# A change to a kernel

A Trainium2 kernel in Tile for eight cores. Each change is traced through the code before it is run; then its result is given, and at the end why.

## The inputs

The reference program's inputs, by name, type and shape, before any split over the cores:

~~~text
x: bfloat16 [2708, 256]
adj: bfloat16 [2708, 2708]
L0_gnn_gat_W: bfloat16 [3, 256, 256]
L0_gnn_gat_a: bfloat16 [3, 512, 1]
L0_gnn_edge_Wih: bfloat16 [768, 256]
L0_gnn_edge_Whh: bfloat16 [768, 256]
L0_gnn_edge_bih: bfloat16 [768]
L0_gnn_edge_bhh: bfloat16 [768]
L0_gnn_node_Wih: bfloat16 [768, 256]
L0_gnn_node_Whh: bfloat16 [768, 256]
L0_gnn_node_bih: bfloat16 [768]
L0_gnn_node_bhh: bfloat16 [768]
L1_gnn_W: bfloat16 [256, 256]
L1_gnn_a_src: bfloat16 [4, 64]
L1_gnn_a_dst: bfloat16 [4, 64]
L1_gnn_bias: bfloat16 [256]
~~~

## The kernel

This version passes the check below. Parts that the changes do not touch are left out, as marked.

~~~python
import numpy as np
import ml_dtypes
import concourse.bass as bass
from concourse import mybir
F32 = mybir.dt.float32
BF = mybir.dt.bfloat16
ALU = mybir.AluOpType
AF = mybir.ActivationFunctionType
AX = mybir.AxisListType
ET = mybir.EngineType
N, H = 2708, 256
R, S, SP, P = 8, 339, 352, 115
TO = (0, 112, 224)
TW = (112, 112, 115)
GROUPS = [list(range(8))]
START = [338 * r + r // 2 for r in range(R)]
TINY = 1e-37
CSH = 40.0
DELTA = 1e-30
BIG = 1e38
PC = 264
def input_shard_spec():
    return {}
def kdim(r, t):
    return 114 if (r % 2 == 0 and t == 2) else TW[t]
def ov(ap):
    (rs, _), inner = ap.ap[0], ap.ap[1]
    return bass.AP(ap.tensor, ap.offset, [[rs, P], [112 * rs, 3], list(inner)])
def kernel(tc, ins, outs):
# ... lines 30 to 32 left out
    x, adj, out = ins["x"], ins["adj"], outs[0]
# ... lines 34 to 43 left out
    def manual(*more):
        return tc.manual_schedule(engines={ET.PE, ET.DVE, ET.Activation} | set(more))
    ms = manual()
    with tc.sbuf_pool(name="sb", bufs=1) as sb:
        ident = sb.tile([128, 128], BF, name="ident")
        nc.sync.dma_start(out=ident[:], in_=eye_d[:, :])
        h_own = sb.tile([P, 3, H], BF, name="h_own")
        nc.sync.dma_start(out=h_own[:], in_=ov(x[bass.ds(start, S), :]))
        own = sb.tile([128, 8], F32, name="own")
        nc.gpsimd.dma_start(out=own[:], in_=own_d[bass.ds(pid, 1), :, :].rearrange("a p r -> (a p) r"))
        ga = sb.tile([128, 3, H], BF, name="ga")
        nc.gpsimd.dma_start(out=ga[:], in_=ins["L0_gnn_gat_a"].rearrange("k o u -> k (o u)")[:, 0:256].partition_broadcast(128))
        A = sb.tile([P, 3, R, S], BF, name="A", tag="A")
        hA = sb.tile([P, R, 3, H], BF, name="hA", tag="hA")
        gW = sb.tile([128, 3, 2, H], BF, name="gW")
        def load_A(r):
            nc.sync.dma_start(out=A[:, :, r, :], in_=ov(adj[bass.ds(start, S), START[r]:START[r] + S]))
        def load_h(r):
            nc.sync.dma_start(out=hA[:, r, :, :], in_=ov(x[START[r]:START[r] + S, :]))
# ... lines 63 to 70 left out
        Aown = sb.tile([P, 3, P], BF, name="Aown")
        for t in range(3):
            nc.gpsimd.dma_start(out=Aown[:, t, :], in_=adj[bass.ds(start + TO[t], P), bass.ds(start + TO[t], P)])
        Wn = {nm: sb.tile([128, 6, H], BF, name="n_" + nm, tag="n_" + nm) for nm in ("edge_Whh", "edge_Wih", "node_Whh", "node_Wih")}
        bcol = sb.tile([128, 4, 6], BF, name="bcol")
        for i, nm in enumerate(("edge_bih", "edge_bhh", "node_bih", "node_bhh")):
            nc.gpsimd.dma_start(out=bcol[:, i, :], in_=ins["L0_gnn_" + nm].rearrange("(b p) -> p b", p=128))
        W1 = sb.tile([128, 2, 256], BF, name="W1")
        nc.gpsimd.dma_start(out=W1[:], in_=ins["L1_gnn_W"].rearrange("(b p) o -> p b o", p=128))
        a1 = sb.tile([128, 2, 256], BF, name="a1")
        nc.gpsimd.dma_start(out=a1[:, 0, :], in_=ins["L1_gnn_a_src"].rearrange("h c -> (h c)").partition_broadcast(128))
        nc.gpsimd.dma_start(out=a1[:, 1, :], in_=ins["L1_gnn_a_dst"].rearrange("h c -> (h c)").partition_broadcast(128))
        sel = sb.tile([P + 1, 128], BF, name="sel")
        nc.gpsimd.dma_start(out=sel[:], in_=sel_d[:, :])
        b1 = sb.tile([128, 256], BF, name="b1")
        nc.gpsimd.dma_start(out=b1[:], in_=ins["L1_gnn_bias"][:].partition_broadcast(128))
        ones = sb.tile([128, 128], BF, name="ones")
        AT = sb.tile([P, R, 3, SP], BF, name="AT", tag="AT")
        PT = sb.tile([P, R, 3, SP], BF, name="PT", tag="PT")
        nc.gpsimd.memset(ones[:], 1.0)
        with tc.psum_pool(name="ps", bufs=2) as ps, ms:
            hT = sb.tile([128, 2, S + 1], BF, name="hT")
            Dm = sb.tile([P, R, P], BF, name="Dm")
            csh = sb.tile([128, 1], F32, name="csh")
            wz = sb.tile([128, 512], BF, name="wz")
            nc.vector.memset(wz[:], 1.0)
            def warm(n, tag="misc", bufs=1, cols=512):
                w_ps = ps.tile([128, 512], F32, tag=tag, bufs=bufs, name="w_ps")
                for _ in range(n):
                    nc.tensor.matmul(w_ps[:, 0:cols], wz[:, 0:128], wz[:, 0:cols], start=True, stop=True)
            warm(8)
            tp = ps.tile([128, 2, 512], BF, tag="tp")
# ... lines 103 to 112 left out
            def at_pe(r):
                tpa = ps.tile([P, 3, 340], BF, tag="tp", name="tpa")
                for tj in range(3):
                    for t in range(3):
                        nc.tensor.transpose(tpa[:, tj, TO[t]:TO[t] + TW[t]], A[0:TW[t], t, r, TO[tj]:TO[tj] + P], ident[0:TW[t], 0:TW[t]])
                if r in (3, 6):
                    nc.vector.tensor_copy(out=AT[:, r, :, 0:S], in_=tpa[:, :, 0:S])
                else:
                    nc.scalar.copy(out=AT[:, r, :, 0:S], in_=tpa[:, :, 0:S])
            def at_diag(r):
                v = AT[:, r, :, :]
                blk = bass.AP(v.tensor, v.offset, [list(v.ap[0]), [SP + 112, 3], [1, P]])
                nc.vector.tensor_tensor(out=blk, in0=blk, in1=Dm[:, r, :].unsqueeze(1).to_broadcast([P, 3, P]), op=ALU.mult)
            def at_mask(r):
                nc.vector.tensor_scalar(out=PT[:, r, :, 0:340], in0=AT[:, r, :, 0:340], scalar1=0.0, scalar2=None, op0=ALU.is_gt)
            ns_ps = [ps.tile([128, S], F32, tag="acc", name="ns_ps") for _ in range(2)]
            def ns_mm(r):
                for fb in range(2):
                    for tj in range(3):
                        K = kdim(r, tj)
                        nc.tensor.matmul(ns_ps[fb][:], hA[0:K, r, tj, fb * 128:(fb + 1) * 128], AT[0:K, r, tj, 0:S],
                                         start=(r == 0 and tj == 0), stop=(r == R - 1 and tj == 2))
            wa = sb.tile([128, 2, 3], F32, name="wa")
            wap = sb.tile([128, 256], F32, name="wap")
            wab = sb.tile([128, 2, 6], BF, name="wab")
            U = sb.tile([P, R, 18], BF, name="U")
            usend = sb.tile([P, 3, 6], BF, name="usend")
            ulo = sb.tile([P, 3, 3], F32, name="ulo")
            uf = sb.tile([P, 3, 3], F32, name="uf")
            dd = sb.tile([P, 3, P], BF, name="dd")
            deH = sb.tile([128, S + 1], BF, name="deH")
# ... lines 144 to 160 left out
            u_ps = ps.tile([P, 3, 6], F32, tag="misc", bufs=1)
# ... lines 162 to 173 left out
            with tc.collective(replica_groups=GROUPS, shared_outs=[U[:]], sems=1) as cc:
                (recv,) = cc.sems
                inc = cc.remote_dma_broadcast_einops(U[:], usend[:].rearrange("p t c -> p (t c)"), remote_sem=recv, repeat="R p f -> S p R f")
                cc.wait_inc(recv, inc, acquire=[U[:]])
            for nm, w in Wn.items():
                nc.vector.memset(w[:, 0, 0:2], 0.0)
                nc.sync.dma_start(out=w[:], in_=ins["L0_gnn_" + nm].rearrange("(b p) f -> p b f", p=128))
            for r in range(4, R):
# ... lines 182 to 186 left out
                if r == 5:
                    deB_ps = ps.tile([128, S], F32, tag="misc", bufs=1)
# ... lines 189 to 192 left out
            ns_mm(R - 1)
            e_ps = ps.tile([128, 3, 6], F32, tag="misc", bufs=1)
            first = True
            for r in range(R):
                for tj in range(3):
                    K = kdim(r, tj)
# ... lines 199 to 202 left out
            elo = sb.tile([P, 3, 3], F32, name="elo")
            nc.vector.tensor_copy(out=elo[:], in_=e_ps[0:P, :, 3:6])
            ef = sb.tile([P, 3, 3], F32, name="ef")
            nc.vector.tensor_tensor(out=ef[:], in0=e_ps[0:P, :, 0:3], in1=elo[:], op=ALU.add)
            esend = sb.tile([P, 9], F32, name="esend")
            nc.vector.scalar_tensor_tensor(out=esend[:].rearrange("p (t c) -> p t c", t=3), in0=ef[:], scalar=0.2, in1=ef[:], op0=ALU.mult, op1=ALU.max)
            E = sb.tile([P, R, 9], F32, name="E")
            with tc.collective(replica_groups=GROUPS, shared_outs=[E[:]], sems=1) as cc:
                (recv,) = cc.sems
                inc = cc.remote_dma_broadcast_einops(E[:], esend[:], remote_sem=recv, repeat="R p f -> S p R f")
                cc.wait_inc(recv, inc, acquire=[E[:]])
            nsT = sb.tile([128, 2, S + 1], BF, name="nsT")
            nc.scalar.copy(out=nsT[:, 0, 0:S], in_=ns_ps[0][:])
            nc.vector.tensor_copy(out=nsT[:, 1, 0:S], in_=ns_ps[1][:])
            bh = sb.tile([128, 2, 4], F32, name="bh")
            bnh = sb.tile([128, 2, 2], F32, name="bnh")
            bni = sb.tile([128, 2, 2], F32, name="bni")
# ... lines 220 to 224 left out
            gg = sb.tile([128, 2, S + 1], BF, name="gg")
            nc.vector.tensor_tensor(out=gg[:, :, 0:S], in0=hT[:, :, 0:S], in1=deH[:, 0:S].unsqueeze(1).to_broadcast([128, 2, S]), op=ALU.mult)
            hg = sb.tile([128, 2, S + 1], BF, name="hg")
            nc.vector.scalar_tensor_tensor(out=hg[:, :, 0:S], in0=gg[:, :, 0:S], scalar=2.0, in1=hT[:, :, 0:S], op0=ALU.mult, op1=ALU.add)
            WT = {}
            def mk_wt(nm, eng):
                wt = sb.tile([128, 2, 768], BF, name="t_" + nm, tag="t_" + nm)
                for fb in range(2):
                    tpw = ps.tile([128, 768], BF, tag="gr", bufs=3, name="tpw")
                    for ob in range(6):
                        nc.tensor.transpose(tpw[:, ob * 128:(ob + 1) * 128], Wn[nm][:, ob, fb * 128:(fb + 1) * 128], ident[:])
                    if eng[fb]:
                        nc.vector.tensor_copy(out=wt[:, fb, :], in_=tpw[:])
                    else:
                        nc.scalar.copy(out=wt[:, fb, :], in_=tpw[:])
                WT[nm] = wt
            def hn_half(g):
                nm = ("edge_Whh", "node_Whh")[g]
                hnh = sb.tile([128, 2, S + 1], BF, name="hnh%d" % g)
                for fb in range(2):
                    a = ps.tile([128, S], F32, tag="tp", name="a")
                    for kb in range(2):
                        nc.tensor.matmul(a[:], WT[nm][:, kb, 512 + fb * 128:512 + (fb + 1) * 128], hT[:, kb, 0:S], start=(kb == 0), stop=(kb == 1))
                    nc.scalar.activation(out=hnh[:, fb, 0:S], in_=a[:], func=AF.Identity, scale=0.5, bias=bnh[:, g, fb:fb + 1])
                return hnh
            class Gru:
                def __init__(self, g, hnh, base2, out, pre_tags, inn_tag):
                    self.g, self.hnh, self.base2, self.out = g, hnh, base2, out
                    self.Wi, self.Wh = WT[("edge_Wih", "node_Wih")[g]], WT[("edge_Whh", "node_Whh")[g]]
                    self.th = sb.tile([128, 4, S + 1], BF, tag="th", name="th")
                    self.pt, self.it = pre_tags, inn_tag
                    self.blk, self.inn_ps, self.n, self.al, self.be = {}, {}, {}, {}, {}
                def pre(self, ob):
                    tag, nb = self.pt[ob]
                    a = ps.tile([128, S], F32, tag=tag, bufs=nb, name="a")
                    for kb in range(2):
                        nc.tensor.matmul(a[:], self.Wh[:, kb, ob * 128:(ob + 1) * 128], hT[:, kb, 0:S], start=(kb == 0), stop=False)
                    self.blk[ob] = a
                def fin(self, ob, xT):
                    a = self.blk[ob]
                    for kb in range(2):
                        nc.tensor.matmul(a[:], self.Wi[:, kb, ob * 128:(ob + 1) * 128], xT[kb], start=False, stop=(kb == 1))
                    nc.scalar.activation(out=self.th[:, ob, 0:S], in_=a[:], func=AF.Tanh, scale=0.5, bias=bh[:, self.g, ob:ob + 1])
                def inn(self, fb, xT):
                    a = ps.tile([128, S], F32, tag=self.it, name="inn")
                    nc.tensor.matmul(a[:], ident[:], self.hnh[:, fb, 0:S], start=True, stop=False)
                    for kb in range(2):
                        nc.tensor.matmul(a[:], self.Wi[:, kb, 512 + fb * 128:512 + (fb + 1) * 128], xT[kb], start=False, stop=False)
                    self.inn_ps[fb] = a
                def tt(self, fb):
                    q = sb.tile([128, S + 1], BF, tag="q", bufs=2, name="q")
                    nc.vector.tensor_tensor(out=q[:, 0:S], in0=self.th[:, fb, 0:S], in1=self.hnh[:, fb, 0:S], op=ALU.mult)
                    self.n[fb] = q
                def tn(self, fb):
                    nc.tensor.matmul(self.inn_ps[fb][:], ident[:], self.n[fb][:, 0:S], start=False, stop=True)
                    n = sb.tile([128, S + 1], BF, tag="n", bufs=2, name="n")
                    nc.scalar.activation(out=n[:, 0:S], in_=self.inn_ps[fb][:], func=AF.Tanh, bias=bni[:, self.g, fb:fb + 1])
                    self.n[fb] = n
                def zparts(self, fb):
                    z = self.th[:, 2 + fb, 0:S]
                    b_ = sb.tile([128, S + 1], BF, tag="be", bufs=2, name="be")
                    nc.vector.tensor_tensor(out=b_[:, 0:S], in0=z, in1=deH[:, 0:S], op=ALU.mult)
                    a_ = sb.tile([128, S + 1], BF, tag="al", bufs=2, name="al")
                    nc.vector.tensor_tensor(out=a_[:, 0:S], in0=z, in1=gg[:, fb, 0:S], op=ALU.mult)
                    nc.vector.tensor_tensor(out=b_[:, 0:S], in0=deH[:, 0:S], in1=b_[:, 0:S], op=ALU.subtract)
                    self.al[fb], self.be[fb] = a_, b_
                def nparts(self, fb):
                    m = sb.tile([128, S + 1], BF, tag="m", bufs=2, name="m")
                    nc.vector.tensor_tensor(out=m[:, 0:S], in0=self.n[fb][:, 0:S], in1=self.be[fb][:, 0:S], op=ALU.mult)
                    self.n[fb] = m
                def zz(self, fb):
                    z = self.th[:, 2 + fb, 0:S]
                    b_ = sb.tile([128, S + 1], BF, tag="be", bufs=2, name="be")
                    nc.vector.tensor_tensor(out=b_[:, 0:S], in0=z, in1=deH[:, 0:S], op=ALU.mult)
                    a_ = sb.tile([128, S + 1], BF, tag="al", bufs=2, name="al")
                    nc.vector.tensor_tensor(out=a_[:, 0:S], in0=z, in1=gg[:, fb, 0:S], op=ALU.mult)
                    nc.vector.tensor_tensor(out=b_[:, 0:S], in0=deH[:, 0:S], in1=b_[:, 0:S], op=ALU.subtract)
                    nc.vector.tensor_tensor(out=a_[:, 0:S], in0=a_[:, 0:S], in1=self.base2[:, fb, 0:S], op=ALU.add)
                    self.al[fb], self.be[fb] = a_, b_
                def yy(self, fb):
                    m = sb.tile([128, S + 1], BF, tag="m", bufs=2, name="m")
                    nc.vector.tensor_tensor(out=m[:, 0:S], in0=self.n[fb][:, 0:S], in1=self.be[fb][:, 0:S], op=ALU.mult)
                    nc.vector.tensor_tensor(out=self.out[:, fb, 0:S], in0=m[:, 0:S], in1=self.al[fb][:, 0:S], op=ALU.add)
            mk_wt("edge_Whh", (0, 1))
            mk_wt("edge_Wih", (0, 1))
            mk_wt("node_Whh", (0, 1))
            mk_wt("node_Wih", (0, 1))
            pf = sb.tile([P, R, 9], F32, name="pf")
            nc.scalar.activation(out=pf[:], in_=E[:], func=AF.Exp, bias=csh[0:P, :])
            pb = sb.tile([P, R, 9], BF, name="pb")
            nc.vector.tensor_copy(out=pb[:], in_=pf[:])
            Ac = sb.tile([P, R, 3, SP], BF, name="Ac", tag="A")
            nc.vector.memset(Ac[:, :, :, 0:2], 0.0)
            for r in range(R):
                nc.sync.dma_start(out=Ac[:, r, :, 0:S], in_=ov(adj[START[r]:START[r] + S, bass.ds(start, S)]))
            hps_ = {}
            def mk_hp(k, r0, r1, eng=nc.vector):
                if k not in hps_:
                    hps_[k] = sb.tile([P, R, 3, 256], BF, tag=("hpA", "hpB", "hpA")[k], name="hp%d" % k)
                for r in range(r0, r1):
                    for tj in range(3):
                        eng.tensor_scalar(out=hps_[k][:, r, tj, :], in0=hA[:, r, tj, :], scalar1=pf[:, r, tj * 3 + k:tj * 3 + k + 1], scalar2=None, op0=ALU.mult)
            dg = sb.tile([P, 3, 3, P], BF, name="dg", tag="OUTX")
            rB = sb.tile([128, 3, S + 1], F32, name="rB")
            def mk_dg(k):
                nc.vector.tensor_tensor(out=dg[:, k, :, :], in0=ident[0:P, 0:P].unsqueeze(1).to_broadcast([P, 3, P]),
                                        in1=rden[:, :, k:k + 1].to_broadcast([P, 3, P]), op=ALU.mult)
            def mk_rB(k):
                a = ps.tile([128, S], F32, tag="gr", bufs=3, name="a")
                for t in range(3):
                    nc.tensor.matmul(a[:, TO[t]:TO[t] + TW[t]], ones[0:TW[t], :], dg[0:TW[t], k, t, 0:TW[t]], start=True, stop=True, skip_group_check=True)
                nc.scalar.copy(out=rB[:, k, 0:S], in_=a[:])
            ZT = {}
            def z_mm(k, fb, r0=0, r1=R):
                if r0 == 0:
                    ZT[k, fb] = ps.tile([128, S], F32, tag="acc", name="z_ps")
                for r in range(r0, r1):
                    for tj in range(3):
                        K = kdim(r, tj)
                        nc.tensor.matmul(ZT[k, fb][:], hps_[k][0:K, r, tj, fb * 128:(fb + 1) * 128], AT[0:K, r, tj, 0:S],
                                         start=(r == 0 and tj == 0), stop=(r == R - 1 and tj == 2))
            def z_ev(k, fb):
                z = sb.tile([128, S + 1], BF, tag="ZT", bufs=4, name="ZT")
                nc.vector.tensor_tensor(out=z[:, 0:S], in0=ZT[k, fb][:], in1=rB[:, k, 0:S], op=ALU.mult)
                ZT[k, fb] = z
            es_ps = []
            def es_mm(k, fb):
                if not es_ps:
                    es_ps.extend(ps.tile([128, S], F32, tag="gr", bufs=3, name="es_ps") for _ in range(2))
                for ob in range(2):
                    nc.tensor.matmul(es_ps[ob][:], gW[:, k, fb, ob * 128:(ob + 1) * 128], ZT[k, fb][:, 0:S],
                                     start=(k == 0 and fb == 0), stop=(k == 2 and fb == 1))
            mk_hp(0, 0, 2)
            mk_hp(0, 6, R, nc.gpsimd)
            hnh0 = hn_half(0)
            hnh1 = hn_half(1)
            den_ps = ps.tile([128, 3, 3], F32, tag="misc", bufs=1)
            first = True
            for r in range(R):
                for tj in range(3):
                    K = kdim(r, tj)
# ... lines 366 to 369 left out
            rden = sb.tile([P, 3, 3], F32, name="rden")
            mk_hp(0, 2, 3)
            base2 = sb.tile([128, 2, S + 1], BF, name="base2")
            nx = [nsT[:, 0, 0:S], nsT[:, 1, 0:S]]
            g0 = Gru(0, hnh0, hg, base2, [("gr", 3)] * 4, "tp")
            for ob in range(3):
                g0.pre(ob)
            g0.fin(0, nx)
            g0.fin(1, nx)
            g0.inn(0, nx)
            g0.pre(3)
            g0.inn(1, nx)
            nc.vector.tensor_scalar(out=rden[:], in0=den_ps[0:P, :, :], scalar1=3.0, scalar2=TINY, op0=ALU.mult, op1=ALU.max)
            g0.tt(0)
            nc.vector.reciprocal(out=rden[:], in_=rden[:])
            g0.tt(1)
            z_mm(0, 0, 0, 3)
            g0.fin(2, nx)
            g0.fin(3, nx)
            mk_hp(0, 3, 5)
            g0.tn(0)
            g0.tn(1)
            z_mm(0, 0, 3, 5)
            mk_hp(0, 5, 6)
            mk_dg(0)
            z_mm(0, 0, 5, R)
            g0.zz(0)
            g0.yy(0)
            mk_dg(1)
            mk_dg(2)
            g0.zz(1)
            g0.yy(1)
            mk_rB(0)
            mk_rB(1)
            mk_rB(2)
            cm_ps = ps.tile([128, 256], F32, tag="misc", bufs=1, name="cm_ps")
            avg = sb.tile([128, 128], BF, name="avg")
            nc.gpsimd.memset(avg[:], 1.0 / 256)
            for fb in range(2):
                nc.tensor.matmul(cm_ps[:], avg[:], W1[:, fb, :], start=(fb == 0), stop=(fb == 1))
            z_ev(0, 0)
            mk_hp(1, 0, 5)
            z_mm(0, 1)
            mk_hp(1, 5, R)
            z_ev(0, 1)
            z_mm(1, 0)
            es_mm(0, 0)
            es_mm(0, 1)
            mk_hp(2, 0, 4)
            z_ev(1, 0)
            mk_hp(2, 4, R)
            z_mm(1, 1)
            Wc = sb.tile([128, 2, 268], BF, name="Wc")
            for fb in range(2):
                nc.vector.tensor_tensor(out=Wc[:, fb, 0:256], in0=W1[:, fb, :], in1=cm_ps[:], op=ALU.subtract)
            ws = sb.tile([128, 2, 8], F32, name="ws")
            for fb in range(2):
                for sd in range(2):
                    for hd in range(4):
                        nc.vector.scalar_tensor_tensor(
                            out=wap[:, 0:64], in0=Wc[:, fb, hd * 64:(hd + 1) * 64], scalar=1.0, in1=a1[:, sd, hd * 64:(hd + 1) * 64],
                            op0=ALU.mult, op1=ALU.mult, accum_out=ws[:, fb, sd * 4 + hd:sd * 4 + hd + 1])
            wcs = Wc[:, :, 256:264].rearrange("p b (h u) -> p b h u", u=2)
            nc.vector.tensor_copy(out=wcs[:, :, :, 0:1], in_=ws[:, :, 0:4].unsqueeze(3))
            nc.vector.tensor_scalar(out=wcs[:, :, :, 1:2], in0=ws[:, :, 0:4].unsqueeze(3), scalar1=-0.8, scalar2=None, op0=ALU.mult)
            nc.vector.tensor_scalar(out=Wc[:, :, 264:268], in0=ws[:, :, 4:8], scalar1=0.8, scalar2=None, op0=ALU.mult)
            z_ev(1, 1)
# ... lines 437 to 439 left out
            nm_ = sb.tile([P + 1, R, 3, SP], BF, name="nm_", tag="hpB")
            nc.vector.memset(Ac[:, :, :, S:SP], 0.0)
            def masks(r0, r1):
                for r in range(r0, r1):
                    eng = nc.gpsimd if r in (2, 3, 5, 6, 7) else nc.vector
                    eng.tensor_scalar(out=nm_[0:P, r, :, 0:340], in0=Ac[:, r, :, 0:340], scalar1=0.5, scalar2=-BIG, op0=ALU.is_le, op1=ALU.mult)
                    nc.vector.tensor_scalar(out=Ac[:, r, :, 0:340], in0=Ac[:, r, :, 0:340], scalar1=0.5, scalar2=None, op0=ALU.is_gt)
            masks(0, 2)
# ... lines 448 to 450 left out
            masks(2, 6)
            z_ev(2, 1)
            masks(6, R)
# ... lines 454 to 457 left out
            esT = sb.tile([128, 2, S + 1], BF, name="esT")
# ... lines 459 to 472 left out
            def y_part(src, fb, first=False, last=False):
                if first:
                    hps.extend(ps.tile([P, 268], F32, tag="gr", bufs=3, name="hps") for _ in range(3))
                    ya = ps.tile([P, 2, 256], F32, tag="tp", name="ya")
                    yb = ps.tile([P, 256], F32, tag="tp", name="yb")
                    yns.extend([ya[:, 0, :], ya[:, 1, :], yb[:]])
                for t in range(3):
                    w = src[:, TO[t]:TO[t] + P]
                    nc.tensor.matmul(yns[t][:, fb * 128:(fb + 1) * 128], w, ident[:], start=(first and t != 1), stop=last, skip_group_check=True)
                    nc.tensor.matmul(hps[t][:], w, Wc[:, fb, :], start=first, stop=last)
# ... lines 483 to 492 left out
            mhalf = sb.tile([P, 1], F32, name="mhalf")
            nc.gpsimd.memset(mhalf[:], -0.5)
            def ln_stats(srcs):
                sts = [sb.tile([P, 6], F32, tag="st", bufs=3, name="st") for _ in srcs]
                mvs = [sb.tile([P, 2], F32, tag="mv", bufs=3, name="mv") for _ in srcs]
                rss = [sb.tile([P, 1], F32, tag="rs", bufs=3, name="rs") for _ in srcs]
                ves = [sb.tile([P, 1], F32, tag="ve", bufs=3, name="ve") for _ in srcs]
                def stage(i, k):
                    if k == 0:
                        nc.vector.bn_stats(out=sts[i][:], in_=srcs[i])
                    elif k == 1:
                        nc.vector.bn_aggr(out=mvs[i][:], in_=sts[i][:])
                    else:
                        nc.vector.tensor_scalar(out=ves[i][:], in0=mvs[i][:, 1:2], scalar1=1e-5, scalar2=None, op0=ALU.add)
                        nc.gpsimd.tensor_tensor(out=rss[i][:], in0=ves[i][:], in1=mhalf[:], op=ALU.pow)
# ... lines 508 to 512 left out
            csend = sb.tile([128, 2, 2], F32, name="csend")
            pay = [sb.tile([P, 4, 66], BF, name="pay%d" % t) for t in range(3)]
            HP = [sb.tile([P, R, PC], BF, name="HP%d" % t, tag=("n_edge_Wih", "n_edge_Whh", "n_node_Wih")[t]) for t in range(3)]
            CS = sb.tile([128, R, 4], F32, name="CS")
            b4b = sb.tile([P, 3, 4], BF, name="b4b")
            b4 = sb.tile([P, 3, 4], F32, name="b4")
            x1b = sb.tile([P, 3, 256], BF, name="x1b")
            nmr = sb.tile([P, 3], F32, name="nmr")
            dgb = sb.tile([P, 3, 4, P], BF, name="dgb", tag="hpA")
            Bt_ps = [ps.tile([128, S], F32, tag=("acc", "acc", "misc", "gr")[hd], bufs=(2, 2, 1, 3)[hd], name="Bt_ps") for hd in range(4)]
            with tc.collective(replica_groups=GROUPS, shared_outs=[h_[:] for h_ in HP] + [CS[:]], sems=4) as cc:
                incs = []
                for t in range(3):
# ... lines 526 to 528 left out
                    ff = sb.tile([P, 4], F32, tag="ff", bufs=3, name="ff")
# ... lines 530 to 532 left out
                    nc.vector.scalar_tensor_tensor(out=nmr[:, t:t + 1], in0=mv[:, 0:1], scalar=-1.0, in1=rs[:], op0=ALU.mult, op1=ALU.mult)
                    incs.append(cc.remote_dma_broadcast_einops(HP[t][:], pay[t][:].rearrange("p h c -> p (h c)"), remote_sem=cc.sems[t], repeat="R p f -> S p R f"))
                for t in range(3):
                    nc.vector.tensor_copy(out=b4[:, t, :], in_=b4b[:, t, :])
                for t in range(3):
                    nc.vector.tensor_tensor(out=dgb[:, t, 0:2, :], in0=ident[0:P, 0:P].unsqueeze(1).to_broadcast([P, 2, P]),
                                            in1=b4b[:, t, 0:2].unsqueeze(2).to_broadcast([P, 2, P]), op=ALU.mult)
                    for hd in range(2, 4):
                        nc.scalar.mul(out=dgb[:, t, hd, :], in_=ident[0:P, 0:P], mul=b4[:, t, hd:hd + 1])
# ... lines 542 to 545 left out
                Bn = sb.tile([P, 2, 340], BF, name="Bn")
                Bt = sb.tile([P, 2, 340], BF, name="Bt")
# ... lines 548 to 554 left out
                for t in range(3):
                    mv, rs = mvs[t]
                    nc.scalar.activation(out=x1b[:, t, :], in_=yns[t], func=AF.Identity, scale=rs[:], bias=nmr[:, t:t + 1])
                ind = sb.tile([P, 2], BF, name="ind")
                nc.vector.tensor_copy(out=ind[:, 1:2], in_=ident[0:P, 114:115])
                nc.vector.tensor_scalar(out=ind[:, 0:1], in0=ident[0:P, 114:115], scalar1=-1.0, scalar2=1.0, op0=ALU.mult, op1=ALU.add)
                zcol = sb.tile([P, 2], BF, name="zcol")
                nc.gpsimd.memset(zcol[:, 0:1], 1.0)
                nc.gpsimd.memset(zcol[:, 1:2], 0.0)
                cs_ps = ps.tile([128, 2, 2], F32, tag="gr", bufs=3, name="cs_ps")
                for fb in range(2):
                    for t in range(3):
                        rhs = ind[0:TW[t], :] if t == 2 else zcol[0:TW[t], :]
                        nc.tensor.matmul(cs_ps[:, fb, :], x1b[0:TW[t], t, fb * 128:(fb + 1) * 128], rhs, start=(fb == 0 and t == 0), stop=(t == 2), skip_group_check=True)
                nc.vector.tensor_copy(out=csend[:], in_=cs_ps[:])
                incs.append(cc.remote_dma_broadcast_einops(CS[:], csend[:].rearrange("p b u -> p (b u)"), remote_sem=cc.sems[3], repeat="R p f -> S p R f"))
                for t in range(3):
                    cc.wait_inc(cc.sems[t], incs[t], acquire=[HP[t][:]])
                cc.wait_inc(cc.sems[3], incs[3], acquire=[CS[:]])
            xb = sb.tile([P, 3, 256], F32, name="xb")
        NW = 4
        wd = [sb.tile([P, 2, SP], BF, name="wd%d" % i) for i in range(NW)]
        wx = [sb.tile([P, 2, SP], BF, name="wx%d" % i) for i in range(NW)]
# ... lines 578 to 580 left out
        W1z = sb.tile([128, 2, 260], BF, name="W1z")
        nc.gpsimd.memset(W1z[:], 0.0)
        for fb in range(2):
            nc.gpsimd.tensor_copy(out=W1z[:, fb, :].rearrange("p (h c) -> p h c", h=4)[:, :, 0:64], in_=W1[:, fb, :].rearrange("p (h c) -> p h c", h=4))
        drow = sb.tile([1, 128 + 260], BF, name="drow")
# ... lines 586 to 588 left out
        with tc.psum_pool(name="ps2", bufs=1, reuse_waits="tile") as ps2, manual(ET.Pool):
            o_ps = [ps2.tile([128, 392], F32, name="o%d" % t) for t in range(3)]
            ks = [(r, tj) for tj in range(3) for r in range(R)]
            Q = [sb.tile([P, R // 2, 3, 2, 340], BF, name="Q%d" % i, tag=("AT", "PT")[i]) for i in range(2)]
            NB = 2
            xq = {}
            def qv(idx):
                r, tj = ks[idx]
                return Q[r // 4][:, r % 4, tj, :, 0:S]
            def mk_q(idx, nh, eng):
                r, tj = ks[idx]
                eng.tensor_tensor(out=qv(idx)[:, 0:nh, :], in0=nm_[0:P, r, tj, 0:S].unsqueeze(1).to_broadcast([P, nh, S]), in1=Bn[:, 0:nh, 0:S], op=ALU.add)
            def build_x(idx):
                r, tj = ks[idx]
                xp = ps2.tile([128, S], F32, tag="xp", bufs=3, name="xp")
                nc.tensor.matmul(xp[:], sel[:], nm_[:, r, tj, 0:S], start=True, stop=True)
                xq[idx] = xp
            def d_max(idx):
                r, tj = ks[idx]
                hpv = HP[tj][:, r, :].rearrange("p (h c) -> p h c", h=4)
                for hd in range(2):
                    nc.vector.tensor_scalar(out=wd[idx % NW][:, hd, 0:340], in0=Bt[:, hd, :], scalar1=hpv[:, 2 + hd, 65:66], scalar2=None, op0=ALU.max)
# ... lines 611 to 619 left out
            for idx, (r, tj) in enumerate(ks):
                K = kdim(r, tj)
# ... lines 622 to 636 left out
                if idx == 12:
                    cst = sb.tile([128, 2], F32, name="cst")
                    nc.vector.tensor_reduce(out=cst[:], in_=CS[:].rearrange("p r (b u) -> p b r u", b=2)[:, :, :, 0], axis=AX.X, op=ALU.add)
                    cst2 = sb.tile([128, 2], F32, name="cst2")
                    nc.vector.tensor_reduce(out=cst2[:], in_=CS[:].rearrange("p (q o) (b u) -> p b q o u", b=2, o=2)[:, :, :, 1, 1], axis=AX.X, op=ALU.add)
                    nc.vector.tensor_tensor(out=cst[:], in0=cst[:], in1=cst2[:], op=ALU.add)
                    mrep = sb.tile([128, 2, 128], BF, name="mrep")
                    nc.vector.tensor_scalar(out=cst[:], in0=cst[:], scalar1=DELTA / N, scalar2=None, op0=ALU.mult)
                    nc.vector.tensor_copy(out=mrep[:], in_=cst[:].unsqueeze(2).to_broadcast([128, 2, 128]))
                if idx == 14:
# ... lines 647 to 657 left out
            x2 = [sb.tile([P, 256], BF, name="x2_%d" % t) for t in range(3)]
            OUT = [sb.tile([P, R, 256], BF, name="OUT%d" % t, tag=("t_edge_Wih", "t_edge_Whh", "t_node_Wih")[t]) for t in range(3)]
            y2 = sb.tile([P, 3, 256], F32, name="y2")
            os_ = sb.tile([P, 3, 4, 65], F32, name="os_")
            with tc.collective(replica_groups=GROUPS, shared_outs=[o_[:] for o_ in OUT], sems=3) as cc:
# ... lines 663 to 666 left out
                rds = [sb.tile([P, 4], F32, tag="rd", bufs=3, name="rd") for _ in range(3)]
                def fin2(t, k):
                    yv = y2[:, t, :].rearrange("p (h c) -> p h c", h=4)
                    if k == 0:
                        nc.vector.tensor_tensor(out=os_[:, t, 0:2, :], in0=os_[:, t, 0:2, :], in1=o_ps[t][0:P, 0:130].rearrange("p (h c) -> p h c", h=2), op=ALU.add)
                    elif k == 1:
                        nc.vector.reciprocal(out=rds[t][:].unsqueeze(2), in_=os_[:, t, :, 64:65])
                    elif k == 2:
                        nc.vector.tensor_tensor(out=yv, in0=os_[:, t, :, 0:64], in1=rds[t][:].unsqueeze(2).to_broadcast([P, 4, 64]), op=ALU.mult)
                    else:
                        nc.vector.tensor_tensor(out=y2[:, t, :], in0=y2[:, t, :], in1=xb[:, t, :], op=ALU.add)
# ... lines 678 to 687 left out
            for t in range(3):
                for b in range(2):
                    K = kdim(b, t)
# ... lines 691 to 695 left out
~~~

## The check

Each version is built for the chip and then run in the instruction-level simulator with its race detector on. The run must end, and the outputs must be finite and agree with the reference within bounds. A version can fail by a data race, a semaphore race, a deadlock, NaN or inf, wrong values, a read of memory that it has not written, or a refusal by the build. The simulator fills memory that was never written with NaN and refuses most reads of bytes that still belong to an earlier tile. Tile gives a tile its slot at its first write; tiles of one tag take their slots in the order in which the code first writes them, while other ready work may be reordered; a deadlock over slots is found when the kernel is built. The race detector takes semaphore waits and drains, with what follows from them, as order. Queue order serves between TensorE's matmuls and transposes, except in the row-tile case below; on another engine it does not order a compute instruction's write after an earlier compute instruction's read, whatever the distance. It also counts as data races, when nothing orders them, two engines on one PSUM bank and 32-partition quadrant, reads included; two matmuls from different row tiles of one tiling mode into one bank and quadrant; and two Pool instructions in which different Q7 cores both read or both write the same 16 partitions, the cores being counted from each operand's start partition. A wait on an engine's compute instruction covers its earlier compute instructions. Most reads of SBUF or PSUM bytes last written under another tensor's name are refused, padding included.

## Change 1, to the kernel above

~~~diff
--- before.py
+++ after.py
@@ -175,21 +175,30 @@
                 (recv,) = cc.sems
                 inc = cc.remote_dma_broadcast_einops(U[:], usend[:].rearrange("p t c -> p (t c)"), remote_sem=recv, repeat="R p f -> S p R f")
                 cc.wait_inc(recv, inc, acquire=[U[:]])
-            for nm, w in Wn.items():
-                nc.vector.memset(w[:, 0, 0:2], 0.0)
-                nc.sync.dma_start(out=w[:], in_=ins["L0_gnn_" + nm].rearrange("(b p) f -> p b f", p=128))
             for r in range(4, R):
                 at_pe(r)
                 ns_mm(r - 1)
                 at_diag(r)
                 if r == 4:
                     nc.vector.tensor_tensor(out=dd[:], in0=Aown[:], in1=ident[0:P, 0:P].unsqueeze(1).to_broadcast([P, 3, P]), op=ALU.mult)
+                if r == 4:
+                    for nm, w in Wn.items():
+                        nc.vector.memset(w[:, 0, 0:2], 0.0)
+                        nc.sync.dma_start(out=w[:], in_=ins["L0_gnn_" + nm].rearrange("(b p) f -> p b f", p=128))
                 if r == 5:
                     deB_ps = ps.tile([128, S], F32, tag="misc", bufs=1)
                     for t in range(3):
                         nc.tensor.matmul(deB_ps[:, TO[t]:TO[t] + TW[t]], ones[0:TW[t], :], dd[0:TW[t], t, 0:TW[t]], start=True, stop=True, skip_group_check=True)
                     nc.scalar.activation(out=deH[:, 0:S], in_=deB_ps[:], func=AF.Copy, scale=0.5)
                 at_mask(r)
+            Wc = sb.tile([128, 2, 268], BF, name="Wc")
+            cm_ps = ps.tile([128, 256], F32, tag="misc", bufs=1, name="cm_ps")
+            avg = sb.tile([128, 128], BF, name="avg")
+            nc.gpsimd.memset(avg[:], 1.0 / 256)
+            for fb in range(2):
+                nc.tensor.matmul(cm_ps[:], avg[:], W1[:, fb, :], start=(fb == 0), stop=(fb == 1))
+            for fb in range(2):
+                nc.vector.tensor_tensor(out=Wc[:, fb, 0:256], in0=W1[:, fb, :], in1=cm_ps[:], op=ALU.subtract)
             ns_mm(R - 1)
             e_ps = ps.tile([128, 3, 6], F32, tag="misc", bufs=1)
             first = True
@@ -222,10 +231,6 @@
             nc.vector.tensor_scalar(out=bnh[:], in0=bv[:, :, 1, 4:6], scalar1=0.5, scalar2=None, op0=ALU.mult)
             nc.vector.tensor_copy(out=bni[:], in_=bv[:, :, 0, 4:6])
             nc.vector.tensor_scalar(out=bh[:], in0=bh[:], scalar1=0.5, scalar2=None, op0=ALU.mult)
-            gg = sb.tile([128, 2, S + 1], BF, name="gg")
-            nc.vector.tensor_tensor(out=gg[:, :, 0:S], in0=hT[:, :, 0:S], in1=deH[:, 0:S].unsqueeze(1).to_broadcast([128, 2, S]), op=ALU.mult)
-            hg = sb.tile([128, 2, S + 1], BF, name="hg")
-            nc.vector.scalar_tensor_tensor(out=hg[:, :, 0:S], in0=gg[:, :, 0:S], scalar=2.0, in1=hT[:, :, 0:S], op0=ALU.mult, op1=ALU.add)
             WT = {}
             def mk_wt(nm, eng):
                 wt = sb.tile([128, 2, 768], BF, name="t_" + nm, tag="t_" + nm)
@@ -305,18 +310,6 @@
                     m = sb.tile([128, S + 1], BF, tag="m", bufs=2, name="m")
                     nc.vector.tensor_tensor(out=m[:, 0:S], in0=self.n[fb][:, 0:S], in1=self.be[fb][:, 0:S], op=ALU.mult)
                     nc.vector.tensor_tensor(out=self.out[:, fb, 0:S], in0=m[:, 0:S], in1=self.al[fb][:, 0:S], op=ALU.add)
-            mk_wt("edge_Whh", (0, 1))
-            mk_wt("edge_Wih", (0, 1))
-            mk_wt("node_Whh", (0, 1))
-            mk_wt("node_Wih", (0, 1))
-            pf = sb.tile([P, R, 9], F32, name="pf")
-            nc.scalar.activation(out=pf[:], in_=E[:], func=AF.Exp, bias=csh[0:P, :])
-            pb = sb.tile([P, R, 9], BF, name="pb")
-            nc.vector.tensor_copy(out=pb[:], in_=pf[:])
-            Ac = sb.tile([P, R, 3, SP], BF, name="Ac", tag="A")
-            nc.vector.memset(Ac[:, :, :, 0:2], 0.0)
-            for r in range(R):
-                nc.sync.dma_start(out=Ac[:, r, :, 0:S], in_=ov(adj[START[r]:START[r] + S, bass.ds(start, S)]))
             hps_ = {}
             def mk_hp(k, r0, r1, eng=nc.vector):
                 if k not in hps_:
@@ -354,10 +347,37 @@
                 for ob in range(2):
                     nc.tensor.matmul(es_ps[ob][:], gW[:, k, fb, ob * 128:(ob + 1) * 128], ZT[k, fb][:, 0:S],
                                      start=(k == 0 and fb == 0), stop=(k == 2 and fb == 1))
-            mk_hp(0, 0, 2)
+            mk_wt("edge_Whh", (0, 1))
+            mk_wt("edge_Wih", (0, 1))
+            gg = sb.tile([128, 2, S + 1], BF, name="gg")
+            nc.vector.tensor_tensor(out=gg[:, :, 0:S], in0=hT[:, :, 0:S], in1=deH[:, 0:S].unsqueeze(1).to_broadcast([128, 2, S]), op=ALU.mult)
+            hg = sb.tile([128, 2, S + 1], BF, name="hg")
+            nc.vector.scalar_tensor_tensor(out=hg[:, :, 0:S], in0=gg[:, :, 0:S], scalar=2.0, in1=hT[:, :, 0:S], op0=ALU.mult, op1=ALU.add)
+            hnh0 = hn_half(0)
+            base2 = sb.tile([128, 2, S + 1], BF, name="base2")
+            nx = [nsT[:, 0, 0:S], nsT[:, 1, 0:S]]
+            g0 = Gru(0, hnh0, hg, base2, [("gr", 3)] * 4, "acc")
+            for ob in range(3):
+                g0.pre(ob)
+            g0.fin(0, nx)
+            g0.fin(1, nx)
+            g0.inn(0, nx)
+            g0.inn(1, nx)
+            g0.fin(2, nx)
+            g0.pre(3)
+            g0.fin(3, nx)
+            pf = sb.tile([P, R, 9], F32, name="pf")
+            nc.scalar.activation(out=pf[:], in_=E[:], func=AF.Exp, bias=csh[0:P, :])
+            pb = sb.tile([P, R, 9], BF, name="pb")
+            nc.vector.tensor_copy(out=pb[:], in_=pf[:])
+            Ac = sb.tile([P, R, 3, SP], BF, name="Ac", tag="A")
+            nc.vector.memset(Ac[:, :, :, 0:2], 0.0)
+            for r in range(R):
+                nc.sync.dma_start(out=Ac[:, r, :, 0:S], in_=ov(adj[START[r]:START[r] + S, bass.ds(start, S)]))
+            mk_hp(0, 0, 1)
             mk_hp(0, 6, R, nc.gpsimd)
-            hnh0 = hn_half(0)
-            hnh1 = hn_half(1)
+            g0.tt(0)
+            g0.tt(1)
             den_ps = ps.tile([128, 3, 3], F32, tag="misc", bufs=1)
             first = True
             for r in range(R):
@@ -367,46 +387,38 @@
                         nc.tensor.matmul(den_ps[:, t, :], PT[0:K, r, tj, TO[t]:TO[t] + 128], pb[0:K, r, tj * 3:tj * 3 + 3],
                                          start=first, stop=(r == R - 1 and tj == 2), skip_group_check=True)
                         first = False
-            rden = sb.tile([P, 3, 3], F32, name="rden")
-            mk_hp(0, 2, 3)
-            base2 = sb.tile([128, 2, S + 1], BF, name="base2")
-            nx = [nsT[:, 0, 0:S], nsT[:, 1, 0:S]]
-            g0 = Gru(0, hnh0, hg, base2, [("gr", 3)] * 4, "tp")
-            for ob in range(3):
-                g0.pre(ob)
-            g0.fin(0, nx)
-            g0.fin(1, nx)
-            g0.inn(0, nx)
-            g0.pre(3)
-            g0.inn(1, nx)
-            nc.vector.tensor_scalar(out=rden[:], in0=den_ps[0:P, :, :], scalar1=3.0, scalar2=TINY, op0=ALU.mult, op1=ALU.max)
-            g0.tt(0)
-            nc.vector.reciprocal(out=rden[:], in_=rden[:])
-            g0.tt(1)
-            z_mm(0, 0, 0, 3)
-            g0.fin(2, nx)
-            g0.fin(3, nx)
-            mk_hp(0, 3, 5)
             g0.tn(0)
             g0.tn(1)
-            z_mm(0, 0, 3, 5)
+            mk_hp(0, 1, 2)
+            mk_wt("node_Whh", (0, 0))
+            rden = sb.tile([P, 3, 3], F32, name="rden")
+            mk_hp(0, 2, 4)
+            nc.vector.tensor_scalar(out=rden[:], in0=den_ps[0:P, :, :], scalar1=3.0, scalar2=TINY, op0=ALU.mult, op1=ALU.max)
+            mk_wt("node_Wih", (0, 0))
+            mk_hp(0, 4, 5)
+            nc.vector.reciprocal(out=rden[:], in_=rden[:])
             mk_hp(0, 5, 6)
-            mk_dg(0)
-            z_mm(0, 0, 5, R)
-            g0.zz(0)
-            g0.yy(0)
-            mk_dg(1)
-            mk_dg(2)
-            g0.zz(1)
-            g0.yy(1)
+            hnh1 = hn_half(1)
+            z_mm(0, 0)
+            for k in range(3):
+                mk_dg(k)
+            for fb in range(2):
+                g0.zz(fb)
+                g0.yy(fb)
+            ws = sb.tile([128, 2, 8], F32, name="ws")
+            for fb in range(2):
+                for sd in range(2):
+                    for hd in range(4):
+                        nc.vector.scalar_tensor_tensor(
+                            out=wap[:, 0:64], in0=Wc[:, fb, hd * 64:(hd + 1) * 64], scalar=1.0, in1=a1[:, sd, hd * 64:(hd + 1) * 64],
+                            op0=ALU.mult, op1=ALU.mult, accum_out=ws[:, fb, sd * 4 + hd:sd * 4 + hd + 1])
+            wcs = Wc[:, :, 256:264].rearrange("p b (h u) -> p b h u", u=2)
+            nc.vector.tensor_copy(out=wcs[:, :, :, 0:1], in_=ws[:, :, 0:4].unsqueeze(3))
+            nc.vector.tensor_scalar(out=wcs[:, :, :, 1:2], in0=ws[:, :, 0:4].unsqueeze(3), scalar1=-0.8, scalar2=None, op0=ALU.mult)
+            nc.vector.tensor_scalar(out=Wc[:, :, 264:268], in0=ws[:, :, 4:8], scalar1=0.8, scalar2=None, op0=ALU.mult)
             mk_rB(0)
             mk_rB(1)
             mk_rB(2)
-            cm_ps = ps.tile([128, 256], F32, tag="misc", bufs=1, name="cm_ps")
-            avg = sb.tile([128, 128], BF, name="avg")
-            nc.gpsimd.memset(avg[:], 1.0 / 256)
-            for fb in range(2):
-                nc.tensor.matmul(cm_ps[:], avg[:], W1[:, fb, :], start=(fb == 0), stop=(fb == 1))
             z_ev(0, 0)
             mk_hp(1, 0, 5)
             z_mm(0, 1)
@@ -419,20 +431,6 @@
             z_ev(1, 0)
             mk_hp(2, 4, R)
             z_mm(1, 1)
-            Wc = sb.tile([128, 2, 268], BF, name="Wc")
-            for fb in range(2):
-                nc.vector.tensor_tensor(out=Wc[:, fb, 0:256], in0=W1[:, fb, :], in1=cm_ps[:], op=ALU.subtract)
-            ws = sb.tile([128, 2, 8], F32, name="ws")
-            for fb in range(2):
-                for sd in range(2):
-                    for hd in range(4):
-                        nc.vector.scalar_tensor_tensor(
-                            out=wap[:, 0:64], in0=Wc[:, fb, hd * 64:(hd + 1) * 64], scalar=1.0, in1=a1[:, sd, hd * 64:(hd + 1) * 64],
-                            op0=ALU.mult, op1=ALU.mult, accum_out=ws[:, fb, sd * 4 + hd:sd * 4 + hd + 1])
-            wcs = Wc[:, :, 256:264].rearrange("p b (h u) -> p b h u", u=2)
-            nc.vector.tensor_copy(out=wcs[:, :, :, 0:1], in_=ws[:, :, 0:4].unsqueeze(3))
-            nc.vector.tensor_scalar(out=wcs[:, :, :, 1:2], in0=ws[:, :, 0:4].unsqueeze(3), scalar1=-0.8, scalar2=None, op0=ALU.mult)
-            nc.vector.tensor_scalar(out=Wc[:, :, 264:268], in0=ws[:, :, 4:8], scalar1=0.8, scalar2=None, op0=ALU.mult)
             z_ev(1, 1)
             z_mm(2, 0)
             es_mm(1, 0)
@@ -441,16 +439,14 @@
             nc.vector.memset(Ac[:, :, :, S:SP], 0.0)
             def masks(r0, r1):
                 for r in range(r0, r1):
-                    eng = nc.gpsimd if r in (2, 3, 5, 6, 7) else nc.vector
-                    eng.tensor_scalar(out=nm_[0:P, r, :, 0:340], in0=Ac[:, r, :, 0:340], scalar1=0.5, scalar2=-BIG, op0=ALU.is_le, op1=ALU.mult)
+                    nc.vector.tensor_scalar(out=nm_[0:P, r, :, 0:340], in0=Ac[:, r, :, 0:340], scalar1=0.5, scalar2=-BIG, op0=ALU.is_le, op1=ALU.mult)
                     nc.vector.tensor_scalar(out=Ac[:, r, :, 0:340], in0=Ac[:, r, :, 0:340], scalar1=0.5, scalar2=None, op0=ALU.is_gt)
-            masks(0, 2)
+            masks(0, 5)
             z_ev(2, 0)
             z_mm(2, 1)
             es_mm(2, 0)
-            masks(2, 6)
+            masks(5, R)
             z_ev(2, 1)
-            masks(6, R)
             g1 = Gru(1, hnh1, base2, None, [("gr", 3), ("tp", 2), ("tp", 2), ("misc", 1)], "acc")
             for ob in range(4):
                 g1.pre(ob)
@@ -513,14 +509,22 @@
             csend = sb.tile([128, 2, 2], F32, name="csend")
             pay = [sb.tile([P, 4, 66], BF, name="pay%d" % t) for t in range(3)]
             HP = [sb.tile([P, R, PC], BF, name="HP%d" % t, tag=("n_edge_Wih", "n_edge_Whh", "n_node_Wih")[t]) for t in range(3)]
+            ind = sb.tile([P, 2, 2], BF, name="ind")
+            nc.gpsimd.memset(ind[:, 0, 0:1], 1.0)
+            nc.gpsimd.memset(ind[:, 0, 1:2], 0.0)
+            nc.gpsimd.tensor_copy(out=ind[:, 1, 1:2], in_=ident[0:P, 114:115])
+            nc.gpsimd.tensor_scalar(out=ind[:, 1, 0:1], in0=ident[0:P, 114:115], scalar1=-1.0, scalar2=1.0, op0=ALU.mult, op1=ALU.add)
             CS = sb.tile([128, R, 4], F32, name="CS")
+            cst = sb.tile([128, 2], F32, name="cst")
+            cst2 = sb.tile([128, 2], F32, name="cst2")
+            mrep = sb.tile([128, 2, 128], BF, name="mrep")
             b4b = sb.tile([P, 3, 4], BF, name="b4b")
             b4 = sb.tile([P, 3, 4], F32, name="b4")
             x1b = sb.tile([P, 3, 256], BF, name="x1b")
             nmr = sb.tile([P, 3], F32, name="nmr")
             dgb = sb.tile([P, 3, 4, P], BF, name="dgb", tag="hpA")
             Bt_ps = [ps.tile([128, S], F32, tag=("acc", "acc", "misc", "gr")[hd], bufs=(2, 2, 1, 3)[hd], name="Bt_ps") for hd in range(4)]
-            with tc.collective(replica_groups=GROUPS, shared_outs=[h_[:] for h_ in HP] + [CS[:]], sems=4) as cc:
+            with tc.collective(replica_groups=GROUPS, shared_outs=[h_[:] for h_ in HP], sems=3) as cc:
                 incs = []
                 for t in range(3):
                     mv, rs = mvs[t]
@@ -530,15 +534,16 @@
                     nc.vector.tensor_scalar(out=ff[:].unsqueeze(2), in0=pay[t][:, :, 64:65], scalar1=rs[:], scalar2=None, op0=ALU.mult)
                     nc.vector.tensor_tensor(out=pay[t][:, :, 0:64], in0=hps[t][:, 0:256].rearrange("p (h c) -> p h c", h=4),
                                             in1=ff[:].unsqueeze(2).to_broadcast([P, 4, 64]), op=ALU.mult)
+                    incs.append(cc.remote_dma_broadcast_einops(HP[t][:], pay[t][:].rearrange("p h c -> p (h c)"), remote_sem=cc.sems[t], repeat="R p f -> S p R f"))
+                for t in range(3):
+                    mv, rs = mvs[t]
                     nc.vector.scalar_tensor_tensor(out=nmr[:, t:t + 1], in0=mv[:, 0:1], scalar=-1.0, in1=rs[:], op0=ALU.mult, op1=ALU.mult)
-                    incs.append(cc.remote_dma_broadcast_einops(HP[t][:], pay[t][:].rearrange("p h c -> p (h c)"), remote_sem=cc.sems[t], repeat="R p f -> S p R f"))
-                for t in range(3):
-                    nc.vector.tensor_copy(out=b4[:, t, :], in_=b4b[:, t, :])
-                for t in range(3):
-                    nc.vector.tensor_tensor(out=dgb[:, t, 0:2, :], in0=ident[0:P, 0:P].unsqueeze(1).to_broadcast([P, 2, P]),
-                                            in1=b4b[:, t, 0:2].unsqueeze(2).to_broadcast([P, 2, P]), op=ALU.mult)
-                    for hd in range(2, 4):
-                        nc.scalar.mul(out=dgb[:, t, hd, :], in_=ident[0:P, 0:P], mul=b4[:, t, hd:hd + 1])
+                for t in range(3):
+                    mv, rs = mvs[t]
+                    nc.scalar.activation(out=x1b[:, t, :], in_=yns[t], func=AF.Identity, scale=rs[:], bias=nmr[:, t:t + 1])
+                for t in range(3):
+                    nc.vector.tensor_tensor(out=dgb[:, t, :, :], in0=ident[0:P, 0:P].unsqueeze(1).to_broadcast([P, 4, P]),
+                                            in1=b4b[:, t, :].unsqueeze(2).to_broadcast([P, 4, P]), op=ALU.mult)
                 for h0 in (0, 2):
                     for t in range(3):
                         for hd in range(h0, h0 + 2):
@@ -553,24 +558,7 @@
                     nc.scalar.copy(out=Bt[:, hd, 0:S], in_=Bt_ps[2 + hd][0:P, :])
                 nc.sync.dma_start(out=nm_[P:P + 1, :, :, 0:S].rearrange("p r t s -> p (r t) s"), in_=Bn[0:1, 1, 0:S].unsqueeze(1).to_broadcast([1, R * 3, S]))
                 for t in range(3):
-                    mv, rs = mvs[t]
-                    nc.scalar.activation(out=x1b[:, t, :], in_=yns[t], func=AF.Identity, scale=rs[:], bias=nmr[:, t:t + 1])
-                ind = sb.tile([P, 2], BF, name="ind")
-                nc.vector.tensor_copy(out=ind[:, 1:2], in_=ident[0:P, 114:115])
-                nc.vector.tensor_scalar(out=ind[:, 0:1], in0=ident[0:P, 114:115], scalar1=-1.0, scalar2=1.0, op0=ALU.mult, op1=ALU.add)
-                zcol = sb.tile([P, 2], BF, name="zcol")
-                nc.gpsimd.memset(zcol[:, 0:1], 1.0)
-                nc.gpsimd.memset(zcol[:, 1:2], 0.0)
-                cs_ps = ps.tile([128, 2, 2], F32, tag="gr", bufs=3, name="cs_ps")
-                for fb in range(2):
-                    for t in range(3):
-                        rhs = ind[0:TW[t], :] if t == 2 else zcol[0:TW[t], :]
-                        nc.tensor.matmul(cs_ps[:, fb, :], x1b[0:TW[t], t, fb * 128:(fb + 1) * 128], rhs, start=(fb == 0 and t == 0), stop=(t == 2), skip_group_check=True)
-                nc.vector.tensor_copy(out=csend[:], in_=cs_ps[:])
-                incs.append(cc.remote_dma_broadcast_einops(CS[:], csend[:].rearrange("p b u -> p (b u)"), remote_sem=cc.sems[3], repeat="R p f -> S p R f"))
-                for t in range(3):
                     cc.wait_inc(cc.sems[t], incs[t], acquire=[HP[t][:]])
-                cc.wait_inc(cc.sems[3], incs[3], acquire=[CS[:]])
             xb = sb.tile([P, 3, 256], F32, name="xb")
         NW = 4
         wd = [sb.tile([P, 2, SP], BF, name="wd%d" % i) for i in range(NW)]
@@ -634,16 +622,27 @@
                 for t in range(3):
                     c = slice(TO[t], TO[t] + 128)
                     nc.tensor.matmul(o_ps[t][:, 260:391], Ac[0:K, r, tj, c], HP[tj][0:K, r, 0:131], start=(idx == 0), stop=False, skip_group_check=True)
-                if idx == 12:
-                    cst = sb.tile([128, 2], F32, name="cst")
+                if idx == 3:
+                    cs_ps = ps2.tile([128, 2, 2], F32, name="cs_ps")
+                    for fb in range(2):
+                        for t in range(3):
+                            nc.tensor.matmul(cs_ps[:, fb, :], x1b[0:TW[t], t, fb * 128:(fb + 1) * 128], ind[0:TW[t], t // 2, :], start=(fb == 0 and t == 0), stop=(t == 2), skip_group_check=True)
+                if idx == 4:
+                    with tc.collective(replica_groups=GROUPS, shared_outs=[CS[:]], sems=1) as cc:
+                        nc.vector.tensor_copy(out=csend[:], in_=cs_ps[:])
+                        inc = cc.remote_dma_broadcast_einops(CS[:], csend[:].rearrange("p b u -> p (b u)"), remote_sem=cc.sems[0], repeat="R p f -> S p R f")
+                        cc.wait_inc(cc.sems[0], inc, acquire=[CS[:]])
+                if idx == 14:
                     nc.vector.tensor_reduce(out=cst[:], in_=CS[:].rearrange("p r (b u) -> p b r u", b=2)[:, :, :, 0], axis=AX.X, op=ALU.add)
-                    cst2 = sb.tile([128, 2], F32, name="cst2")
                     nc.vector.tensor_reduce(out=cst2[:], in_=CS[:].rearrange("p (q o) (b u) -> p b q o u", b=2, o=2)[:, :, :, 1, 1], axis=AX.X, op=ALU.add)
+                if idx == 15:
                     nc.vector.tensor_tensor(out=cst[:], in0=cst[:], in1=cst2[:], op=ALU.add)
-                    mrep = sb.tile([128, 2, 128], BF, name="mrep")
+                    nc.vector.tensor_copy(out=b4[:], in_=b4b[:])
+                if idx == 16:
                     nc.vector.tensor_scalar(out=cst[:], in0=cst[:], scalar1=DELTA / N, scalar2=None, op0=ALU.mult)
+                if idx == 17:
                     nc.vector.tensor_copy(out=mrep[:], in_=cst[:].unsqueeze(2).to_broadcast([128, 2, 128]))
-                if idx == 14:
+                if idx == 19:
                     for t in range(3):
                         for fb in range(2):
                             nc.tensor.matmul(o_ps[t][:, 0:260], mrep[:, fb, :], W1z[:, fb, :], start=False, stop=False, skip_group_check=True)
~~~

### Trace

1. Inventory, in diff order.
- `Wn` memsets and loads move into the `r == 4` trip.
- `Wc`, `cm_ps` (tag "misc") and `avg` move ahead of `ns_mm(R - 1)`.
- `gg`, `hg`, `mk_wt`, `pf`, `pb` and `Ac` move below the helper definitions. `g0` runs earlier, with its `inn` tiles in "acc" instead of "tp".
- `mk_hp(0, ...)` is cut differently, and both node weights are evacuated by ScalarE.
- `ws` and the tail of `Wc` move ahead of `mk_rB`.
- `masks` runs wholly on VectorE, as (0,5) and (5,R).
- `ind` becomes [P,2,2] and replaces `zcol`. `cst`, `cst2` and `mrep` are declared early.
- The HP collective drops to 3 semaphores. `x1b` moves up, `dgb` is built by one VectorE op per t, and `b4` is written later.
- `cs_ps` moves to `ps2` at idx 3, CS gets its own collective at idx 4, and the reductions spread over idx 14 to 17, with use at 19.

2. `Wn`. Each of the four loads still follows `nc.vector.memset(w[:, 0, 0:2], 0.0)` on its own tile, and the first readers are the transposes in `mk_wt`, far below. Tile orders the write pair and the read from the access patterns. Closed.

3. Tag "misc", one slot. First writes run: `u_ps`, `deB_ps` at r=5, `cm_ps`, `e_ps`, `den_ps`, then the fourth tile of `g1`, then `w_ps` of `warm(10)`, then `Bt_ps[2]`. Could `cm_ps` block? `deB_ps` is last read by the `deH` activation in r=5. `cm_ps` is read by the two `Wc` subtractions, which stand on VectorE before anything that needs `e_ps`. PE takes `ns_mm(R - 1)` and then `e_ps`, waiting for VectorE only, while VectorE's preceding work is `at_mask(7)`. There is no cycle. `avg` comes from the Pool memset and `W1` from its DMA, both written under those names. The open `ns_ps` accumulations are in "acc" banks, so `cm_ps` with start=True clears bits elsewhere; the Trainium skill's PSUM page confines that clear to the bank and quadrants of the output.

4. Tag "acc", two slots. `ns_ps[0]` and `ns_ps[1]` hold both until `nc.scalar.copy(out=nsT[:, 0, 0:S]...)` and the VectorE copy of `nsT[:, 1, ...]`, both above. Then `inn(0)` and `inn(1)` take the slots. Could `z_mm(0, 0)` arrive while both are held? Its code stands after `g0.tn(0)` and `g0.tn(1)`, whose activations are the last readers. `tn` needs `tt`, on VectorE after `mk_hp(0, 0, 1)`, which needs `pf`. ScalarE order is fin 0, 1, 2, 3, exp, tn. The exp waits for E only. No wait points backward.

5. Tag "gr", three slots. Edge transposes take four tiles, each copied at once. `pre(0..2)` fill three slots; `fin(0)`, `fin(1)`, `fin(2)` release them, and only then does `pre(3)` write. After `fin(3)` come four node tiles, evacuated by ScalarE behind `tn(1)`. Then `mk_rB` three times, then `es_ps`. The old code wrote `pre(3)` before `fin(2)`; the new order holds fewer slots. Tag "tp": `hnh0` uses two, `hnh1` two, each read by its activation; `g1` comes later.

6. Names and closures. `Gru(0,...)` looks up only the edge entries of `WT`, both made. `hn_half(1)` needs `WT["node_Whh"]`, made above it. `mk_hp` reads `pf` and `mk_dg` reads `rden` only when called, after both exist. `hg` and `base2` precede `zz`.

7. Coverage of `hps_[0]`: VectorE writes r = 0, then 1, then 2 and 3, then 4, then 5; Pool writes 6 and 7. All eight precede `z_mm(0, 0)`, which now runs over all r in one call. The start flag falls at r=0, tj=0 and the stop at r=7, tj=2.

8. `ws` and `Wc`. Columns 0:256 come from step 3. The 16 accumulations give `ws`, then 256:264 and 264:268 are filled. `y_part` reads all 268 later. No byte is left unwritten.

9. Masks. `nm_` shares "hpB" with hp1, whose last reader is `z_mm(1, 1)`. `masks(0, 5)` on VectorE waits for that PE work, whose inputs (`mk_hp(1, 5, R)`, `z_ev(0, 1)` and `z_ev(1, 0)`) are earlier on VectorE. `z_ev(1, 1)` is earlier too, so `z_mm(2, 0)` gets its acc slot. Columns 339 of `Ac` come from `memset(Ac[:, :, :, S:SP], 0.0)`. Rows 0–4 and 5–7 cover all eight; the in-place `is_gt` follows its `is_le` read on one engine, with Tile's dependency.

10. `ind`. Slice 0 is [1, 0], the old `zcol`; slice 1 is [1-e, e], the old `ind`. `t // 2` gives 0, 0, 1. Values match. The Pool operands are all SBUF and all start at partition 0, so each core keeps its own rows.

11. `dgb`. `[P, 4, P]` against `b4b[:, t, :]` broadcast covers all four heads, from bf16 inputs that the earlier head-0/1 form already used. `b4` is now written at idx 15. Is it read sooner? The printed readers were the two `scalar.mul` lines, both removed. Lines 548-554, 611-636, 647-657 and 663-666 are partly or wholly left out, so any reader there cannot be judged.

12. `x1b` reads `yns` with `rs` and `nmr`, and all three `nmr` columns are written in the loop just above. `x1b` has its own slot, so it lives until idx 3. `Bt_ps[3]` needs a "gr" slot freed by an `hps` evacuation, which comes before it.

13. PSUM in `ps2`. `o_ps` takes three banks (392·4 = 1568 bytes each), `xp` three, and `cs_ps` one: seven of eight from printed lines. `cs_ps` starts with fb=0, t=0, which clears the bank; fb=1, t=0 finds clear bits and overwrites. Its bank is its own, so no `o_ps` accumulation loses bits.

14. New collective inside a section with Pool scheduled by hand. Can its wait hold back its own send? Program order is the cs matmuls (idx 3), the csend copy, the broadcast, then `wait_inc`. Every core sends before it waits, and the copy depends only on earlier PE work. The HP waits come before the loop. So neither a local nor a cross-core cycle appears. On semaphores: three then one then three, each wait using the `inc` its own broadcast returned. The U and E collectives are separate objects of the same form; how semaphore numbers are recycled is not printed, and nothing shown pairs one wait with another's increments.

15. Tail. CS is acquired at idx 4 and reduced at 14. `cst` is summed at 15, scaled at 16, copied to `mrep` at 17, and used by PE at 19 of 0..23. `o_ps` was started at idx 0 and stays open. `W1z` is unchanged. Each in-place `cst` step is a VectorE dependency that Tile tracks.

16. Weighing. No failure follows from a printed line. The riskiest access is the CS exchange moved into the loop, closed by `cc.wait_inc(cc.sems[0], inc, acquire=[CS[:]])` ahead of the idx 14 reductions. The remaining doubt is the unseen readers of `b4` and any unseen bank in `ps2`. The forecast is a pass.

Verdict before the run: it passes the check (chance of passing: 77 in 100).

### Result

The version passed the check.

## Why change 1 passed

A near version deadlocked:

~~~text
concourse.bass_interp.DeadlockException: Deadlock detected!
Tile e_ps_404 (needed by I-405, InstMatmult from kernel.py::207) is waiting for a slot of tag 'misc' of pool 'ps' (bufs=1); all of that tag's slots are held by cm_ps_393.
If the tiles on a line above must be live at the same time, raise bufs= for their tag or give some of them another tag.
Core 0, ins I-406, InstMatmult from kernel.py::207 deadlocked waiting for instruction I-405, InstMatmult from kernel.py::207 to start in instruction I-406
Core 0, ins I-407, InstMatmult from kernel.py::207 deadlocked waiting for instruction I-406, InstMatmult from kernel.py::207 to start in instruction I-407
[cut]
~~~

From that version to this one:

~~~diff
--- before.py
+++ after.py
@@ -198,4 +198,6 @@
             for fb in range(2):
                 nc.tensor.matmul(cm_ps[:], avg[:], W1[:, fb, :], start=(fb == 0), stop=(fb == 1))
+            for fb in range(2):
+                nc.vector.tensor_tensor(out=Wc[:, fb, 0:256], in0=W1[:, fb, :], in1=cm_ps[:], op=ALU.subtract)
             ns_mm(R - 1)
             e_ps = ps.tile([128, 3, 6], F32, tag="misc", bufs=1)
@@ -404,6 +406,4 @@
                 g0.zz(fb)
                 g0.yy(fb)
-            for fb in range(2):
-                nc.vector.tensor_tensor(out=Wc[:, fb, 0:256], in0=W1[:, fb, :], in1=cm_ps[:], op=ALU.subtract)
             ws = sb.tile([128, 2, 8], F32, name="ws")
             for fb in range(2):
~~~

The place most likely to break is tag "misc" of pool `ps`, which has one slot (`bufs=1`). The change puts `cm_ps` in front of `e_ps`, and tiles of one tag are first written in code order, so `e_ps` cannot start until the last reader of `cm_ps` has run. In this version those readers, `nc.vector.tensor_tensor(out=Wc[:, fb, 0:256], in0=W1[:, fb, :], in1=cm_ps[:], op=ALU.subtract)`, stand directly after the `cm_ps` matmuls. They precede `elo`, the first printed VectorE line that reads `e_ps`.

The near version left both subtractions after `g0.zz(fb)` and `g0.yy(fb)`. Its message names the pair: `e_ps_404` waits for a "misc" slot, all held by `cm_ps_393`, and I-405 cannot start. The rest of the cycle follows from the code and is likely: VectorE is in `manual_schedule`, so the subtractions lay behind the `elo` copy, which reads `e_ps`. They also lay behind the whole chain `esend`, E, `pf`, `mk_hp`.

The deciding rule, slot order within a tag, comes from the check's statement; the message reports the held slot.

The moved CS exchange holds too: `acquire=[CS[:]]` makes the idx 14 reductions wait for the count, while `wait_inc` itself holds no engine.

On a chip. No chip run of this version is shown, and a pass in the simulator leaves that open.

The trace in hindsight. The forecast was right. Step 3 decided it, placing the `Wc` subtractions before anything that needs `e_ps`.

False details:
- Step 3, "First writes run: `u_ps`": `warm(8)` writes `w_ps` in "misc" earlier.
- Step 3, "waiting for VectorE only": `ns_mm(R - 1)` also reads the `AT` slice that ScalarE copies for r = 7.
- Step 5, "only then does `pre(3)` write": its slot needs only one release, the first being `fin(0)`'s; only PE order puts it after `fin(2)`'s matmuls.
- Step 9, "`z_ev(1, 1)` is earlier too, so `z_mm(2, 0)` gets its acc slot": `z_ev(1, 0)` already frees one.
- Step 9 also lists `z_ev(1, 0)` among the inputs of `z_mm(1, 1)`: that work takes its slot after `z_ev(0, 1)` and does not need `z_ev(1, 0)`.
- Step 11, "the two `scalar.mul` lines": one line, run for two heads.
- - Step 14, "The HP waits come before the loop": the `wait_inc` calls do, but they execute nothing; the waits fall later, among others at the readers of `HP`: `d_max(0)` ahead of the loop, the other readers inside it.

The pass settles, for the simulator, the doubts about unseen `b4` readers and the `ps2` bank count, which rested on left-out lines, and step 14's unprinted semaphore recycling.

To carry over. When a new tile is put into a one-slot tag ahead of another tile, check that its last reader stands, in hand-scheduled engine order, before anything that depends on the next tile of that tag.
